# A change to a kernel

A Trainium2 kernel in Tile. Each change is traced through the code before it is run; then its result is given, and at the end why.

## The inputs

From the reference program:

~~~python
kernel_name = 'mk_adaln_d2_jaxref_r4_15f364'
~~~

The reference program's inputs, by name, type and shape:

~~~text
L0_attn_x: float32 [2, 1024, 512]
L0_attn_Wk: float32 [64, 512]
L0_attn_Wv: float32 [64, 512]
L0_attn_Wq: float32 [64, 512]
L0_attn_Wa_w: float32 [64, 512]
L0_attn_Wa_b: float32 [64]
L0_attn_lam: float32 [64]
L0_attn_norm_w: float32 [64]
L0_attn_Wo: float32 [512, 64]
L0_ffn_w_gate_up: float32 [4096, 512]
L0_ffn_w_proj: float32 [512, 2048]
L0_c: float32 [2, 512]
L0_wmod: float32 [512, 3072]
L1_attn_time_decay: float32 [512]
L1_attn_time_first: float32 [512]
L1_attn_time_mix_key: float32 [1, 1, 512]
L1_attn_time_mix_value: float32 [1, 1, 512]
L1_attn_time_mix_receptance: float32 [1, 1, 512]
L1_attn_Wk: float32 [512, 512]
L1_attn_Wv: float32 [512, 512]
L1_attn_Wr: float32 [512, 512]
L1_attn_Wo: float32 [512, 512]
L1_ffn_wq_gate: int32 [1408, 512]
L1_ffn_s_gate: float32 [1408]
L1_ffn_wq_up: int32 [1408, 512]
L1_ffn_s_up: float32 [1408]
L1_ffn_wq_down: int32 [512, 1408]
L1_ffn_s_down: float32 [512]
L1_c: float32 [2, 512]
L1_wmod: float32 [512, 3072]
~~~

## The kernel

This version passes the check below. Parts that the changes do not touch are left out, as marked.

~~~python
from contextlib import ExitStack
import concourse.bass as bass
import concourse.tile as tile
from concourse import mybir
from concourse.masks import make_identity
from concourse._compat import with_exitstack
F32 = mybir.dt.float32
BF16 = mybir.dt.bfloat16
F32R = mybir.dt.float32r
I32 = mybir.dt.int32
AF = mybir.ActivationFunctionType
ALU = mybir.AluOpType
PSUM = bass.MemoryType.PSUM
P = 128
B, S, D = 2, 1024, 512
ND = D // P
TT = 64
NC = S // TT
GT = 2
NG = NC // GT
TG = GT * TT
NTOK = GT * P
GF = 4
NTF = GF * P
LAG = 2
DS = 64
LEVELS = (1, 2, 4, 8, 16, 32)
H0 = 2048
NH0 = H0 // P
H1 = 1408
NH1 = H1 // P
DH = D // 2
MC = 64
LN_EPS = 1e-5
F32_EPS = 1.1920928955078125e-07
@with_exitstack
def block_pair_kernel(ctx: ExitStack, tc: tile.TileContext, a: dict, out: bass.AP):
    nc = tc.nc
    def pool(stack, name, bufs=1, **kw):
        return stack.enter_context(tc.tile_pool(name=name, bufs=bufs, **kw))
# ... lines 41 to 43 left out
    wts = pool(ctx, "wts")
    w0 = pool(ctx, "w0")
    qp = pool(ctx, "qp", bufs=2)
    def ct(shape, name, dt=F32, p=None):
        return (p or const).tile(shape, dt, tag=name, name=name)
# ... lines 49 to 72 left out
    for key, val in (("ln", LN_EPS), ("rms_y", 1e-6), ("rms_h", F32_EPS)):
# ... lines 74 to 77 left out
    def load_x(c0, c1):
        for b in range(B):
            nc.sync.dma_start(
                xs[b * TT:(b + 1) * TT, c0:c1, :],
                a["x"][b, c0 * TT:c1 * TT, :].rearrange("(c t) n -> t c n", t=TT),
            )
    def small_vec(src, name, cols):
        t = ct([P, cols], name)
        nc.sync.dma_start(t, src.rearrange("(c p) -> p c", p=P))
        return t
    def twice(src, name):
        t = ct([P, 1], name)
        for b in range(B):
            nc.sync.dma_start(t[b * DS:(b + 1) * DS, :], src.unsqueeze(1))
        return t
    def cond(layer):
        cT = ct([P, ND, B], f"cT{layer}")
        nc.sync.dma_start(cT, a[f"c{layer}"].rearrange("(k p) b -> p k b", p=P))
        sc = ct([P, ND, B], f"sc{layer}")
        nc.scalar.activation(sc, cT, AF.Sigmoid)
        scp = ct([P, ND, MC], f"scp{layer}")
        nc.vector.memset(scp, 0.0)
        nc.vector.tensor_mul(scp[:, :, 0:B], sc, cT)
        return scp
    def load_wmod(wmp, layer, i, eng):
        halves = []
        for s in range(2):
            wm = wmp.tile([P, ND, DH], F32, tag="wm", name=f"wm{layer}_{i}_{s}", bufs=3)
            c0 = i * D + s * DH
            eng.dma_start(
                wm, a[f"wmod{layer}"][:, c0:c0 + DH].rearrange("(k p) n -> p k n", p=P)
            )
            halves.append(wm)
        return halves
    def mod_rows(wm, psp, tag, scp, name, tmp):
        ps = psp.tile([P, D], F32, tag=tag, name=f"ps_{name}")
        for s in range(2):
            for k in range(ND):
                r = k % 2 * MC
                nc.tensor.matmul(
                    ps[r:r + MC, s * DH:(s + 1) * DH], scp[:, k, :], wm[s][:, k, :],
                    start=(k < 2), stop=(k >= 2),
                )
        rows = tmp.tile([P, D], F32, tag="mrow", name=f"mrow_{name}")
        nc.scalar.copy(rows, ps)
        return rows
    def mod_cols(rows, psp, tag, name, plus_one):
        ps = psp.tile([P, ND, B], F32, tag=tag, name=f"pc_{name}")
        for d in range(ND):
            nc.tensor.matmul(
                ps[:, d, :], rows[:, d * P:(d + 1) * P], pick[:, 0:P:TT], start=True, stop=True
            )
        t = ct([P, ND * B], name)
        nc.vector.tensor_scalar_add(t, ps.rearrange("p d b -> p (d b)"), 1.0 if plus_one else 0.0)
        return t
    def mod_gate(rows, psp, tag, name, p):
        ps = psp.tile([P, D], F32, tag=tag, name=f"pg_{name}")
        nc.tensor.matmul(ps, pick, rows, start=True, stop=True)
        g = ct([P, D], name, p=p)
        mag = work.tile([P, D], F32, tag="mag", name=f"mag_{name}")
        nc.scalar.activation(mag, ps, AF.Abs)
        nc.vector.tensor_scalar_max(mag, mag, 0.25)
        nc.vector.tensor_scalar(g, ps, 0.0, 2.0, ALU.is_ge, ALU.mult)
        nc.vector.scalar_tensor_tensor(g, g, 1.0, mag, ALU.subtract, ALU.mult)
        return g
    def norm_tokens(g, tile_of, name):
        mv = small.tile([P, GF, 2], F32, tag="mvf", name=f"mv_{name}")
        for j in range(GF):
            st = small.tile([P, 6], F32, tag="st", name=f"st_{name}_{j}")
# ... lines 147 to 149 left out
        xns = []
# ... lines 151 to 156 left out
        return xns
    def modulated(xns, pt_of, ht_of, layer, parts, name):
        for d in range(ND):
            pt = pt_of([P, GF, B, TT], f"pt_{name}_{d}")
            for j in range(GF):
                nc.tensor.transpose(
                    pt[:, j].rearrange("p b t -> p (b t)"), xns[j][:, d * P:(d + 1) * P], ident
                )
            if len(parts) == 1:
                htv = parts[0][:, d]
                ht = htv.rearrange("p (j b t) -> p j b t", j=GF, b=B)
            else:
                ht = ht_of([P, GF, B, TT], f"ht_{name}_{d}")
                htv = ht.rearrange("p j b t -> p (j b t)")
            for b in range(B):
                k = d * B + b
                nc.scalar.activation(
                    ht[:, :, b], pt[:, :, b], AF.Identity,
                    scale=mods[f"cb{layer}"][:, k:k + 1], bias=mods[f"sb{layer}"][:, k:k + 1],
                )
            if len(parts) == 2:
                hh, hl = parts
                nc.scalar.copy(hh[:, d], htv)
                eng = nc.vector if d % 2 else nc.gpsimd
                eng.tensor_tensor(hl[:, d], htv, hh[:, d].bitcast(F32), ALU.subtract)
    def residual(c, po, rs, gate, name):
        t = work.tile([P, D], F32, tag="res", name=f"res_{name}_{c}")
        if rs is None:
            nc.vector.tensor_tensor(t, po, gate, ALU.mult)
        else:
            nc.vector.scalar_tensor_tensor(t, po, rs, gate, ALU.mult, ALU.mult)
        nc.gpsimd.tensor_tensor(x[c], x[c], t, ALU.add)
    def rsqrt(src, count, key, n, name):
        r = small.tile([P, n], F32, tag=f"irms_{key}", name=f"rs_{name}")
        nc.vector.tensor_scalar(r, src, 1.0 / count, eps[key], ALU.mult, ALU.add)
        nc.gpsimd.tensor_tensor(r, r, mhalf.to_broadcast([P, n]), ALU.pow)
        return r
    mods = {}
    with ExitStack() as la:
        wgu = [
            wts.tile([P, ND, 2, 4 * P], F32R, tag=f"wa{s}", name=f"wgu{s}") for s in range(4)
# ... lines 198 to 235 left out
        def both(to, weights, moving, start=True, stop=True, **kw):
            for b in range(B):
                rows = slice(b * DS, (b + 1) * DS)
                nc.tensor.matmul(
                    to[rows], weights[rows], moving[rows], start=start, stop=stop, **kw
                )
        def project(g):
            mv = small.tile([P, GT, 2], F32, tag="mv", name=f"mv_a_{g}")
            for j in range(GT):
                st = small.tile([P, 6], F32, tag="st", name=f"st_a_{g}_{j}")
# ... lines 246 to 248 left out
            off = small.tile([P, GT], F32, tag="off", name=f"off_a_{g}")
            nc.vector.scalar_tensor_tensor(off, mv[:, :, 0], -1.0, rstd, ALU.mult, ALU.mult)
            xns = []
            for j in range(GT):
                xn = work.tile([P, D], F32, tag="xn", name=f"xn_a_{g}_{j}", bufs=2)
# ... lines 254 to 257 left out
            hT = proj.tile([P, ND, GT, B, TT], F32, tag="hT", name=f"hTa_{g}")
            for d0 in range(0, ND, 2):
                pt = ps_p.tile([P, 2, GT, B, TT], F32, tag="pp", name=f"pt_a_{g}_{d0}")
# ... lines 261 to 273 left out
            pk = ps_p.tile([P, 3, TG], F32, tag="pp", name=f"pk_{g}")
# ... lines 275 to 282 left out
            sq = proj.tile([P, 2, TG], F32, tag="kqsq", name=f"kqsq_{g}")
            nc.scalar.activation(sq, pk[:, 0:2, :], AF.Square)
            al = proj.tile([P, TG], F32, tag="al", name=f"al_{g}", bufs=2)
            nc.scalar.activation(al, pk[:, 2, :], AF.Tanh, scale=0.5, bias=wab)
            nc.scalar.activation(al, al, AF.Exp, scale=clog, bias=clog)
            pv = ps_p.tile([P, GT, DS], F32, tag="pp", name=f"pv_{g}")
# ... lines 289 to 294 left out
            v = scan.tile([P, GT, DS], F32, tag="v", name=f"v_{g}")
            nc.scalar.copy(v, pv)
            pn = ps_p.tile([P, 2, B], F32, tag="pp", name=f"pn_{g}")
            for i in range(2):
                nc.tensor.matmul(pn[:, i, :], sq[:, i, :], bcols, start=True, stop=True)
            rt = small.tile([P, 2 * B], F32, tag="rt", name=f"rt_{g}")
            nc.vector.tensor_scalar_max(rt, pn.rearrange("p i b -> p (i b)"), 1e-24)
            nc.gpsimd.tensor_tensor(rt, rt, mhalf.to_broadcast([P, 2 * B]), ALU.pow)
            rb = proj.tile([P, 2 * B, DS], F32, tag="rb", name=f"rb_{g}")
            nc.scalar.copy(rb, rt.unsqueeze(2).to_broadcast([P, 2 * B, DS]))
            pr = ps_p.tile([P, 2, TG], F32, tag="pp", name=f"pr_{g}")
# ... lines 306 to 310 left out
            rn = proj.tile([P, 2, TG], F32, tag="rn", name=f"rn_{g}")
            nc.scalar.copy(rn, pr)
            kqr = proj.tile([P, 3, TG], F32, tag="kqr", name=f"kqr_{g}", bufs=2)
# ... lines 314 to 316 left out
        def pairs(g, kqr, al, v):
# ... lines 318 to 320 left out
            kl = pair.tile([P, GT, TT], F32, tag="kl", name=f"kl_{g}", bufs=2)
# ... lines 322 to 325 left out
            pd = ps_g.tile([P, GT, TT], F32, tag="pg", name=f"pd_{g}")
# ... lines 327 to 332 left out
            for h in LEVELS:
                nb = TT // (2 * h)
                ps = ps_g.tile([P, GT, 3, TT // 2], F32, tag="pg", name=f"pg_{g}_{h}")
# ... lines 336 to 358 left out
                nxt = pair.tile([P, GT * nb], F32, tag=f"tot{h}", name=f"tot_{g}_{h}")
                nc.vector.tensor_tensor(nxt, tv[:, :, 0], tv[:, :, 1], ALU.mult)
                tot = nxt
            atot = scan.tile([P, GT], F32, tag="atot", name=f"atot_{g}")
            nc.vector.tensor_copy(atot, tot)
            pe = ps_g.tile([P, GT, 2, TT], F32, tag="pg", name=f"pe_{g}")
# ... lines 365 to 367 left out
            kem = scan.tile([P, GT, 2, TT], F32, tag="kem", name=f"kem_{g}")
            nc.scalar.copy(kem, pe)
            im = pair.tile([P, GT, TT], F32, tag="im", name=f"im_{g}")
# ... lines 371 to 373 left out
            pm2 = ps_g.tile([P, GT, TT], F32, tag="pg", name=f"pm2_{g}")
            for j in range(GT):
                both(pm2[:, j], gmv[:, j, 0], kem[:, j, 1])
            m2 = pair.tile([P, GT, TT], F32, tag="m2", name=f"m2_{g}")
            nc.scalar.copy(m2, pm2)
            pse = ps_g.tile([P, GT, TT], F32, tag="pg", name=f"pse_{g}")
            for j in range(GT):
                both(pse[:, j], m2[:, j], im[:, j])
            inv = scan.tile([P, GT, TT], F32, tag="inv", name=f"inv_{g}")
# ... lines 383 to 385 left out
        def surprise(pe, name):
            t = "_t" if name[-1] == "t" else ""
            sq = step.tile([P, DS], F32, tag=f"sq{t}", name=f"sq_{name}")
            err = step.tile([P, 1], F32, tag=f"err{t}", name=f"err_{name}")
            th = step.tile([P, 1], F32, tag=f"th{t}", name=f"th_{name}")
            nc.scalar.activation(sq, pe, AF.Square, accum_out=err)
            nc.scalar.activation(th, err, AF.Tanh, scale=0.5 / (1.0 + 1e-6))
            return th
        def twice_residual(pu, th, w, name):
            z = "_t" if name[-1] == "t" else ""
            t = step.tile([P, DS], F32, tag=f"rt{z}", name=f"rt_{name}")
            nc.vector.scalar_tensor_tensor(t, w, -2.0, pu, ALU.mult, ALU.add)
            r = step.tile([P, DS], F32, tag=f"r{z}", name=f"r_{name}")
            nc.vector.scalar_tensor_tensor(r, pu, th, t, ALU.mult, ALU.add)
            return r
        def chunk_in(j, ops, name):
            gbv, kqd, kem, inv, atot, v = ops
            h = state[0]
            be = ps_u.tile([P, 2, DS], F32, tag="u", name=f"u_{name}")
            nc.tensor.matmul(
                be, ident, v[:, j].unsqueeze(1).to_broadcast([P, 2, DS]), start=True, stop=True
            )
            for i in range(2):
                both(be[:, i], kqd[:, i, j], h, start=False, skip_group_check=True)
            return be[:, 0], be[:, 1]
        def chunk_out(j, ops, w, yT, ysq, name):
            gbv, kqd, kem, inv, atot, v = ops
            h = state[0]
            ph = ps_c.tile([P, DS], F32, tag="c", name=f"ph_{name}")
            both(ph, kem[:, j, 0], w)
            hn = step.tile([P, DS], F32, tag="h", name=f"h_{name}")
            nc.vector.scalar_tensor_tensor(hn, h, atot[:, j:j + 1], ph, ALU.mult, ALU.add)
            state[0] = hn
            py = ps_o.tile([P, TT], F32, tag="o", name=f"py_{name}")
# ... lines 420 to 425 left out
        def delta_chunk(c, j, ops, yT, ysq):
            gbv, kqd, kem, inv, atot, v = ops
            pu, pe = chunk_in(j, ops, f"{c}")
            b0 = step.tile([P, DS], F32, tag="b0", name=f"b0_{c}")
            nc.vector.tensor_copy(b0, pu)
            pw = ps_c.tile([P, DS], F32, tag="c", name=f"pw_{c}")
            both(pw, inv[:, j], b0)
            wa = step.tile([P, DS], F32, tag="wa", name=f"wa_{c}")
# ... lines 434 to 437 left out
            pd = ps_c.tile([P, DS], F32, tag="c", name=f"pd_{c}")
            both(pd, inv[:, j], r)
            w = step.tile([P, DS], F32, tag="w", name=f"w_{c}")
            nc.vector.scalar_tensor_tensor(w, pd, 0.5, wa, ALU.mult, ALU.add)
            dw = step.tile([P, DS], F32, tag="dw", name=f"dw_{c}")
# ... lines 443 to 447 left out
            for t, to in ((r, miss), (w, size)):
                sq = step.tile([P, DS], F32, tag="sq_t", name=f"sq_{c}_{to.name}")
                nc.scalar.activation(sq, t, AF.Square, accum_out=to[:, c:c + 1])
        def general_chunk(c, j, ops, yT, ysq, gp):
            gbv, kqd, kem, inv, atot, v = ops
            pu, pe = chunk_in(j, ops, f"{c}_g")
            be0 = gp.tile([P, 2, DS], F32, tag="b0", name=f"b0_{c}_g")
            w = gp.tile([P, DS], F32, tag="w", name=f"w_{c}_g")
# ... lines 456 to 458 left out
            with tc.For_i(0, TT):
                be = ps_u.tile([P, 2, DS], F32, tag="u", name=f"u_{c}_s")
# ... lines 461 to 465 left out
                pd = ps_c.tile([P, DS], F32, tag="c", name=f"pd_{c}_s")
# ... lines 467 to 469 left out
        def attention_out(g, yT, ysq, name):
            pss = ps_o.tile([P, GT], F32, tag="o", name=f"pssy_{name}")
            for j in range(GT):
                both(pss[:, j:j + 1], ysq[:, j], ones)
            r = rsqrt(pss, DS, "rms_y", GT, f"y_{name}")
            for j in range(GT):
                po = ps_o.tile([P, D], F32, tag="o", name=f"poa_{name}_{j}")
                both(po, yT[:, j], wo)
                residual(GT * g + j, po, r[:, j:j + 1], mods["ga0"], "a")
        def scan_all(chunk, p, name):
            h = p.tile([P, DS], F32, tag="h", name=f"h_init{name}")
            nc.vector.memset(h, 0.0)
            state[0] = h
            for g in range(NG):
# ... lines 484 to 486 left out
                yT = scan.tile([P, GT, TT], F32, tag="yT", name=f"yT_{g}{name}")
                ysq = scan.tile([P, GT, TT], F32, tag="ysq", name=f"ysq_{g}{name}")
# ... lines 489 to 494 left out
        for key, i, eng in (("sa0", 0, nc.sync), ("ca0", 1, nc.scalar)):
# ... lines 496 to 502 left out
        nc.scalar.activation(clog, clog, AF.Exp, scale=-1.0)
# ... lines 504 to 514 left out
        def ternary(dst, src, psp, tag, name):
            def qt(tag):
                return qp.tile([P, 512], BF16, tag=tag, name=f"{tag}_{name}")
            st = qp.tile([P, 512], F32, tag="qst", name=f"qst_{name}")
# ... lines 519 to 523 left out
            pm = psp.tile([P, 512], F32, tag=tag, name=f"pm_{name}")
# ... lines 525 to 536 left out
        later = [(0, n) for n in ("ga0", "sb0", "cb0", "gb0")]
# ... lines 538 to 552 left out
        def quantize(n):
            for d, s in blocks[:n]:
                ternary(
                    wgu[s % 4][:, d, s // 4, :],
                    a["wgu"][d * P:(d + 1) * P, s * 512:(s + 1) * 512], ps_q, "q", f"gu{d}_{s}",
                )
            del blocks[:n]
# ... lines 560 to 562 left out
        held = ct([P, 1], "held", p=w0a)
        nc.vector.tensor_reduce(held, miss, mybir.AxisListType.X, ALU.add)
        pf = ps_q.tile([1, 1], F32, tag="q", name="pf")
        nc.tensor.matmul(pf, held, ones, start=True, stop=True)
# ... lines 567 to 580 left out
        wpp = pool(ctx, "wpp")
        wp = [wpp.tile([P, 4, D], F32R, tag=f"wp{s}", name=f"wp{s}") for s in range(4)]
        misc = pool(ctx, "ps_mm", bufs=4, space=PSUM)
        ps_o = pool(la, "ps_o", bufs=1, space=PSUM)
        ffn = work = pool(la, "ffn", bufs=2)
        def ffn_norm(g):
            return norm_tokens(g, lambda j: ffn.tile(
                [P, D], F32, tag="xnf", name=f"xn_f_{g}_{j}", bufs=GF
            ), f"f_{g}")
        def ffn_parts(g, xns):
            hh = ffn.tile([P, ND, NTF], F32R, tag="hh", name=f"hh_{g}", bufs=1)
            hl = ffn.tile([P, ND, NTF], F32R, tag="hl", name=f"hl_{g}", bufs=1)
            modulated(
                xns, lambda shape, n: misc.tile(shape, F32, tag="gu", name=n),
                lambda shape, n: ffn.tile(shape, F32, tag="ht", name=n), "0", (hh, hl), f"f_{g}",
            )
            return hh, hl
        def ternary_ffn(g, parts, between):
            acc = ffn.tile([P, NTF], F32, tag="acc", name=f"acc_{g}", bufs=1)
            pos = [
                ps_o.tile([P, D], F32, tag=f"po{j}", name=f"pof_{g}_{j}") for j in range(GF)
            ]
            def project_out(i, *hs):
                for z, part in enumerate(hs):
                    for j in range(GF):
                        nc.tensor.matmul(
                            pos[j], part[:, j * P:(j + 1) * P], wp[i // 4][:, i % 4, :],
                            start=(i == 0 and z == 0), stop=(i == NH0 - 1 and z == 1),
                        )
            hs = []
            for i in range(NH0):
                if g == 0:
                    ternary(
                        wp[i // 4][:, i % 4, :], a["wp"][i * P:(i + 1) * P, :], misc, "gu", f"p{i}"
                    )
                gu = []
                for s in range(2):
                    o = misc.tile([P, NTF], F32, tag="gu", name=f"gu_{g}_{i}_{s}")
                    n = 0
                    for d in range(ND):
                        for part in parts:
                            nc.tensor.matmul(
                                o, wgu[i // 4][:, d, s, (i % 4) * P:(i % 4 + 1) * P],
                                part[:, d],
                                start=(n == 0), stop=(n == 2 * ND - 1),
                            )
                            n += 1
                    gu.append(o)
                sg = ffn.tile([P, NTF], F32, tag="sg", name=f"sg_{g}_{i}")
                nc.scalar.activation(sg, gu[0], AF.Sigmoid)
                nc.vector.tensor_tensor(sg, gu[0], sg, ALU.mult)
                h = sg
                nc.vector.tensor_tensor(h, gu[1], sg, ALU.mult)
                h1 = ffn.tile([P, NTF], F32R, tag="h0h", name=f"h0h_{g}_{i}", bufs=LAG + 1)
                nc.scalar.copy(h1, h)
                h2 = ffn.tile([P, NTF], F32R, tag="h0l", name=f"h0l_{g}_{i}", bufs=LAG + 1)
                nc.gpsimd.tensor_tensor(h2, h, h1.bitcast(F32), ALU.subtract)
                if i == 0:
                    nc.scalar.activation(acc, h, AF.Square)
                else:
                    hq = ffn.tile([P, NTF], F32, tag="hq", name=f"hq_{g}_{i}", bufs=1)
                    nc.scalar.activation(hq, h, AF.Square)
                    nc.gpsimd.tensor_tensor(acc, acc, hq, ALU.add)
                hs.append((h1, h2))
                if i >= LAG:
                    project_out(i - LAG, *hs[i - LAG])
                between(i)
            for i in range(NH0 - LAG, NH0):
                project_out(i, *hs[i])
            pss = misc.tile([P, GF], F32, tag="gu", name=f"pssf_{g}")
            for j in range(GF):
                nc.tensor.matmul(
                    pss[:, j:j + 1], acc[:, j * P:(j + 1) * P], ones, start=True, stop=True
                )
            r = rsqrt(pss, H0, "rms_h", GF, f"h_{g}")
            for j in range(GF):
                residual(GF * g + j, pos[j], r[:, j:j + 1], mods["gb0"], "f")
        parts = ffn_parts(0, ffn_norm(0))
        for g in range(NC // GF):
            later = []
            def between(i):
                if g + 1 < NC // GF:
                    if i == NH0 - 4:
                        later.append(ffn_norm(g + 1))
                    if i == NH0 - 1:
                        later.append(ffn_parts(g + 1, later.pop()))
            ternary_ffn(g, parts, between)
            parts = later[0] if later else None
    HS = 4
    NS = -(-NH1 // HS)
    nsq = NS * ND * 2 + NH1
    isize = ct([P, nsq], "isize")
    nc.vector.memset(isize, 0.0)
    zp = ct([P, 1], "zp")
    nc.vector.memset(zp, -128.0)
    zero = ct([P, 1], "zero")
    nc.vector.memset(zero, 0.0)
    def set_width(s):
        return min(HS, NH1 - s * HS)
    def gate_up(s, dt=F32R, name=""):
        return wts.tile([P, ND, 2, HS * P], dt, tag=f"wa{s}", name=f"wi{s}{name}")
    def down(s, dt=F32R, name=""):
        n = set_width(s)
        if s == NS - 1:
            return ffn.tile([P, n, D], dt, tag="wd", name=f"wdi{s}{name}", bufs=1)
        return wpp.tile([P, n, D], dt, tag=f"wp{s * 3}", name=f"wdi{s}{name}")
    def to_float(t, src, stage, col, junk, name):
        n = t.shape[-1]
        st = stage()[:, 0:n]
        nc.sync.dma_start(st, src)
        nc.scalar.activation(t, st, AF.Identity, bias=zp)
        if junk is not None:
            nc.scalar.activation(
                junk[:, 0:n], t.bitcast(F32), AF.Square, accum_out=isize[:, col:col + 1]
            )
    def convert_gate_up(s, t, stage, junk=None):
        n = set_width(s) * P
        for d in range(ND):
            for z, key in enumerate(("wq_gate", "wq_up")):
                to_float(
                    t[:, d, z, 0:n], a[key][d * P:(d + 1) * P, s * HS * P:s * HS * P + n],
                    stage, (s * ND + d) * 2 + z, junk, f"g{s}_{d}_{z}",
                )
    def convert_down(i, wdi, stage, junk=None):
        to_float(
            wdi[i // HS][:, i % HS], a["wq_down"][i * P:(i + 1) * P, :], stage,
            NS * ND * 2 + i, junk, f"d{i}",
        )
    def int_parts(g, xns, split, name, pt_of, ht_of):
        if split and g % 2:
            hp = wts.tile([P, 2, ND, NTF], F32R, tag="wa3", name=f"hp_{g}{name}")
            hps = [hp[:, z] for z in range(2)]
        else:
            hps = [
                wpp.tile(
                    [P, ND, NTF], F32R if split else F32, tag=f"wp{1 + z}", name=f"hp_{g}_{z}{name}"
                ) for z in range(1 + split)
            ]
        modulated(xns, pt_of, ht_of, "1", hps, f"i_{g}{name}")
        return hps
    wgi, wkvr = [], []
    for s, key in enumerate(("wk1", "wv1", "wr1", "wo1")):
        if s < NS:
            wgi.append(gate_up(s))
        t = wpp.tile([P, ND, D], F32, tag=f"wp{s}", name=f"w1_{key}")
        nc.sync.dma_start(t, a[key].rearrange("(k p) n -> p k n", p=P))
        wkvr.append(t)
    wo1 = wkvr.pop()
    HB = 2 * B
    with ExitStack() as lr:
        pw = pool(lr, "ps_pw", bufs=2, space=PSUM)
        at = pool(lr, "at", bufs=1)
        work = at
        tmix = ct([P, 3, ND], "tmix", p=at)
        for i, n in enumerate(("mk", "mv", "mr")):
            nc.sync.dma_start(tmix[:, i, :], a[n].rearrange("(c p) -> p c", p=P))
        pos = ct([P, ND], "wpos", p=at)
        nc.sync.dma_start(pos, a["td"].rearrange("(c p) -> p c", p=P))
        nc.scalar.activation(pos, pos, AF.Exp)
        decay = ct([P, ND], "decay", p=at)
        nc.vector.tensor_scalar_mul(decay, pos, -1.0)
        first = ct([P, ND], "first", p=at)
        nc.sync.dma_start(first, a["tf"].rearrange("(c p) -> p c", p=P))
        nfirst = ct([P, ND], "nfirst", p=at)
        nc.vector.tensor_scalar_mul(nfirst, first, -1.0)
        dec = ct([P, ND, B, TG + 1], "dec", p=at)
        nc.vector.tensor_copy(
            dec, decay.unsqueeze(2).unsqueeze(3).to_broadcast([P, ND, B, TG + 1])
        )
        nc.vector.memset(dec[:, :, :, 0:1], -2e38)
        s1z = [ct([P, HB, TG + 1], f"s1_{z}", p=at) for z in range(2)]
        for z in range(2):
            nc.gpsimd.memset(s1z[z][:, :, 0:1], 0.0)
        kvt = wts.tile([P, 4 * HS * P * 2], F32, tag="wa3", name="kvt")
        nk, nv = HB * (TG + 1), HB * TG
        keys, vals, recs = [], [], []
        for z in range(2):
            o = z * (nk + 2 * nv)
            keys.append(kvt[:, o:o + nk].rearrange("p (r t) -> p r t", r=HB))
            vals.append(kvt[:, o + nk:o + nk + nv].rearrange("p (r t) -> p r t", r=HB))
            recs.append(
                kvt[:, o + nk + nv:o + nk + 2 * nv].rearrange("p (r t) -> p r t", r=HB)
            )
            nc.gpsimd.memset(keys[z][:, :, 0:1], -1e38)
        stage = kvt[:, 2 * (nk + 2 * nv):2 * (nk + 2 * nv) + HS * P].bitcast(I32)
        hlast = [None]
        mlast, ndlast = [None, None], [None, None]
        def front(g):
            mv = small.tile([P, GT, 2], F32, tag="mv", name=f"mv_w_{g}")
            for j in range(GT):
                st = small.tile([P, 6], F32, tag="st", name=f"st_w_{g}_{j}")
                nc.vector.bn_stats(st, x[GT * g + j])
                nc.vector.bn_aggr(mv[:, j, :], st)
            rstd = rsqrt(mv[:, :, 1], 1.0, "ln", GT, f"w_{g}")
            off = small.tile([P, GT], F32, tag="off", name=f"off_w_{g}")
            nc.vector.scalar_tensor_tensor(off, mv[:, :, 0], -1.0, rstd, ALU.mult, ALU.mult)
            xns = []
            for j in range(GT):
                xn = qp.tile([P, D], F32, tag="qst", name=f"xn_w_{g}_{j}")
                nc.scalar.activation(
                    xn, x[GT * g + j], AF.Identity, scale=rstd[:, j:j + 1], bias=off[:, j:j + 1]
                )
                xns.append(xn)
            hT = at.tile([P, ND * B, TG + 1], F32, tag="hT", name=f"hT_w_{g}", bufs=2)
            if g == 0:
                nc.vector.memset(hT[:, :, 0:1], 0.0)
            else:
                nc.gpsimd.tensor_copy(hT[:, :, 0:1], hlast[0][:, :, TG:TG + 1])
            hlast[0] = hT
            for d0 in range(0, ND, 2):
                pt = misc.tile([P, 2, GT, B, TT], F32, tag="gu", name=f"pt_w_{g}_{d0}")
                for e in range(2):
# ... lines 793 to 798 left out
                    for b in range(B):
                        k = d * B + b
                        nc.scalar.activation(
                            hT[:, k, 1:TG + 1].rearrange("p (j t) -> p j t", j=GT), pt[:, e, :, b],
                            AF.Identity,
                            scale=mods["ca1"][:, k:k + 1], bias=mods["sa1"][:, k:k + 1],
                        )
            diff = at.tile([P, ND * B, TG], F32, tag="diff", name=f"diff_{g}")
            nc.vector.tensor_tensor(diff, hT[:, :, 1:TG + 1], hT[:, :, 0:TG], ALU.subtract)
            for i in range(3):
                xm = []
                for d, tag in enumerate(("q_ab", "q_sg", "q_sc", "q_m")):
                    t = qp.tile([P, B, TG], F32, tag=tag, name=f"xm_{g}_{i}_{d}")
# ... lines 812 to 817 left out
                for z in range(2):
                    ps = misc.tile([P, HB, TG], F32, tag="gu", name=f"pkvr_{g}_{i}_{z}")
# ... lines 820 to 827 left out
                    if i == 0:
                        if g:
                            nc.gpsimd.tensor_copy(
                                keys[z][:, :, 0:1], mlast[z][:, :, TG:TG + 1]
                            )
                        nc.scalar.copy(keys[z][:, :, 1:TG + 1], ps)
                    elif i == 1:
                        nc.scalar.copy(vals[z], ps)
                    else:
                        nc.scalar.activation(recs[z], ps, AF.Exp, scale=-1.0)
        def flat(t):
            return t.rearrange("p r t -> p (r t)")
        def recurrence(g, z, rw):
            k, v, ez = keys[z], vals[z], recs[z]
            name = f"{g}_{z}"
            m = at.tile([P, HB, TG + 1], F32, tag="m", name=f"m_{name}", bufs=2)
            nc.vector.tensor_tensor_scan(
                flat(m), dec[:, 2 * z:2 * z + 2].rearrange("p c b t -> p (c b t)"), flat(k),
                zero, ALU.add, ALU.max,
            )
            dd = at.tile([P, HB, TG], F32, tag="dd", name=f"dd_{name}", bufs=2)
            nc.vector.tensor_tensor(dd, m[:, :, 0:TG], k[:, :, 1:TG + 1], ALU.subtract)
            mlast[z] = m
            s1 = s1z[z]
            sv = at.tile([P, 2, HB, TG + 1], F32, tag="sv", name=f"sv_{name}")
            ee = at.tile([P, 2, HB, TG], F32, tag="ee", name=f"ee_{name}")
            s2 = sv[:, 1, :, 1:TG + 1]
            if g:
                nc.gpsimd.tensor_copy(sv[:, :, :, 0:1], ndlast[z][:, :, :, TG:TG + 1])
            else:
                nc.gpsimd.memset(sv[:, :, :, 0:1], 0.0)
            for to, sign, bias in (
                (s2, 1.0, decay), (s1[:, :, 1:TG + 1], -1.0, pos),
                (ee[:, 1], 1.0, nfirst), (dd, -1.0, first),
            ):
                for c in range(2):
                    rows = slice(c * B, (c + 1) * B)
                    nc.scalar.activation(
                        to[:, rows], dd[:, rows], AF.Relu, scale=sign,
                        bias=bias[:, 2 * z + c:2 * z + c + 1],
                    )
                nc.scalar.activation(to, to, AF.Exp, scale=-1.0)
            nc.vector.tensor_tensor(sv[:, 0, :, 1:TG + 1], s2, v, ALU.mult)
            nd = at.tile([P, 2, HB, TG + 1], F32, tag="nd", name=f"nd_{name}", bufs=2)
            for n in range(2):
                nc.vector.tensor_tensor_scan(
                    flat(nd[:, n]), flat(s1), flat(sv[:, n]), zero, ALU.mult, ALU.add
                )
            ndlast[z] = nd
            nc.vector.tensor_tensor(ee[:, 0], ee[:, 1], v, ALU.mult)
            o = nd[:, :, :, 0:TG]
            nc.vector.tensor_tensor(
                o, o, dd.unsqueeze(1).to_broadcast([P, 2, HB, TG]), ALU.mult
            )
            nc.vector.tensor_tensor(o, o, ee, ALU.add)
            num, den = o[:, 0], o[:, 1]
            nc.vector.scalar_tensor_tensor(den, ez, 1.0, den, ALU.add, ALU.mult)
            nc.vector.reciprocal(den, den)
            nc.vector.tensor_tensor(
                rw[:, 2 * z:2 * z + 2].rearrange("p c b t -> p (c b) t"), num, den, ALU.mult
            )
        def rwkv_out(g, rw):
            for j in range(GT):
                po = pw.tile([P, D], F32, tag="pw", name=f"pow_{g}_{j}")
                for c in range(ND):
                    for b in range(B):
                        nc.tensor.matmul(
                            po[b * TT:(b + 1) * TT], rw[:, c, b, j * TT:(j + 1) * TT],
                            wo1[:, c, :], start=(c == 0), stop=(c == ND - 1),
                        )
                residual(GT * g + j, po, None, mods["ga1"], "w")
        front(0)
        hsg = ct([P, NH1], "hsgate")
        nc.sync.dma_start(hsg, a["s_gate"].rearrange("(c p) -> p c", p=P))
        nc.vector.tensor_scalar_mul(hsg, hsg, 0.5)
        sprod = ct([P, NH1], "sprod")
        nc.sync.dma_start(sprod, a["s_up"].rearrange("(c p) -> p c", p=P))
        nc.vector.tensor_mul(sprod, sprod, hsg)
        gb1 = mods["gb1"]
        sdn = w0.tile([P, D], F32, tag="gb0", name="sdn")
        nc.sync.dma_start(sdn, a["s_down"].unsqueeze(0).to_broadcast([P, D]))
        nc.vector.tensor_mul(gb1, gb1, sdn)
        for g in range(NG):
            rw = at.tile([P, ND, B, TG], F32, tag="rw", name=f"rw_{g}")
            for z in range(2):
                recurrence(g, z, rw)
            if g + 1 < NG:
                front(g + 1)
            rwkv_out(g, rw)
            if g < NS:
                junk = at.tile([P, HS * P], F32, tag="junk", name=f"junk_{g}")
                convert_gate_up(g, wgi[g], lambda: stage, junk)
        xn2 = [
            at.tile([P, 2, D], F32, tag="hT", name=f"xn_i_{j}", bufs=2) for j in range(2)
        ]
        parts = int_parts(
            0, norm_tokens(0, lambda j: xn2[j // 2][:, j % 2], "i_0"), True, "",
            lambda shape, n: misc.tile(shape, F32, tag="gu", name=n),
            lambda shape, n: qp.tile(shape, F32, tag="qst", name=n),
        )
        wdi = [down(0)]
        for i in range(HS):
            junk = at.tile([P, HS * P], F32, tag="junk", name=f"junk_d{i}")
            convert_down(
                i, wdi, (lambda: stage) if i % 2 else
                (lambda: w0.tile([P, D], I32, tag="gb0", name="ist_d")), junk
            )
    lf = ExitStack()
    ps_o = pool(lf, "ps_o1", bufs=1, space=PSUM)
    ffn = pool(lf, "ffn1", bufs=2)
    def int_stage():
        return ffn.tile([P, D], I32, tag="ist", name="ist", bufs=3)
    def gu_tile(shape, n):
        return misc.tile(shape, F32, tag="gu", name=n)
    def ht_tile(shape, n):
        return ffn.tile(shape, F32, tag="ht", name=n)
    def int_norm(g, name):
        return norm_tokens(g, lambda j: ffn.tile(
            [P, D], F32, tag="xnf", name=f"xn_i_{g}_{j}{name}", bufs=GF
        ), f"i_{g}{name}")
    def int_out(g, pos, name):
        for j in range(GF):
            c = GF * g + j
            o = ffn.tile([P, D], F32, tag="oi", name=f"oi_{c}{name}", bufs=GF)
# ... lines 952 to 960 left out
    def int_ffn(g, parts, wgi, wdi, between, name):
        pos = [
            ps_o.tile([P, D], F32, tag=f"po{j}", name=f"poi_{g}_{j}{name}") for j in range(GF)
        ]
        last_part = len(parts) - 1
        def project_out(i, *hs):
            for z, part in enumerate(hs):
                for j in range(GF):
                    nc.tensor.matmul(
                        pos[j], part[:, j * P:(j + 1) * P], wdi[i // HS][:, i % HS, :],
                        start=(i == 0 and z == 0), stop=(i == NH1 - 1 and z == last_part),
                    )
        def project_last(i, *hs):
            for j in range(GF):
                for z, part in enumerate(hs):
                    nc.tensor.matmul(
                        pos[j], part[:, j * P:(j + 1) * P], wdi[i // HS][:, i % HS, :],
                        start=False, stop=(z == last_part),
                    )
        hs = []
        for i in range(NH1):
            gu = []
            for s in range(2):
                o = misc.tile([P, NTF], F32, tag="gu", name=f"gui_{g}_{i}_{s}{name}")
# ... lines 985 to 991 left out
            th = ffn.tile([P, NTF], F32, tag="th", name=f"th_{g}_{i}{name}", bufs=LAG + 2)
# ... lines 993 to 996 left out
            if last_part:
                h1 = ffn.tile([P, NTF], F32R, tag="h0h", name=f"h1h_{g}_{i}", bufs=LAG + 1)
                nc.scalar.copy(h1, h)
                h2 = ffn.tile([P, NTF], F32R, tag="h0l", name=f"h1l_{g}_{i}", bufs=LAG + 1)
# ... lines 1001 to 1011 left out
    NF = NC // GF
    wdi += [down(s) for s in range(1, NS)]
    for g in range(NF):
        later = []
        def between(i):
            if g == 0 and i + HS < NH1:
                junk = ffn.tile([P, D], F32, tag="ist", name=f"junk_e{i}", bufs=3)
                convert_down(i + HS, wdi, int_stage, junk)
            if g + 1 < NF:
                if i == NH1 - 5:
                    later.append(int_norm(g + 1, ""))
                if i == NH1 - 3:
                    later.append(int_parts(
                        g + 1, later.pop(), True, "", gu_tile, ht_tile
                    ))
        int_ffn(g, parts, wgi, wdi, between, "")
        parts = later[0] if later else None
# ... lines 1029 to 1031 left out
    pf = misc.tile([1, 1], F32, tag="gu", name="pfi")
# ... lines 1033 to 1051 left out
_SRC = {
# ... lines 1053 to 1069 left out
def kernel(**inputs):
# ... lines 1071 to 1075 left out
    for short, (name, transposed) in _SRC.items():
# ... lines 1077 to 1083 left out
        args[short] = nc.dram_tensor(
            f"in_{short}", v.shape, mybir.dt.from_np(v.dtype), kind="ExternalInput"
        ).ap()
    out = nc.dram_tensor("out_0", (B, S, D), F32, kind="ExternalOutput").ap()
# ... lines 1088 to 1092 left out
~~~

## The check

Each version is built for the chip and then run in the instruction-level simulator with its race detector on. The run must end, and the outputs must be finite and agree with the reference within bounds. A version can fail by a data race, a semaphore race, a deadlock, NaN or inf, wrong values, a read of memory that it has not written, or a refusal by the build. The simulator fills memory that was never written with NaN and refuses most reads of bytes that still belong to an earlier tile. Tile gives a tile its slot at its first write; tiles of one tag take their slots in the order in which the code first writes them, while other ready work may be reordered; a deadlock over slots is found when the kernel is built.

## Change 1, to the kernel above

~~~diff
--- before.py
+++ after.py
@@ -655,116 +655,84 @@
             r = rsqrt(pss, H0, "rms_h", GF, f"h_{g}")
             for j in range(GF):
                 residual(GF * g + j, pos[j], r[:, j:j + 1], mods["gb0"], "f")
-        parts = ffn_parts(0, ffn_norm(0))
-        for g in range(NC // GF):
-            later = []
-            def between(i):
-                if g + 1 < NC // GF:
-                    if i == NH0 - 4:
-                        later.append(ffn_norm(g + 1))
-                    if i == NH0 - 1:
-                        later.append(ffn_parts(g + 1, later.pop()))
-            ternary_ffn(g, parts, between)
-            parts = later[0] if later else None
-    HS = 4
-    NS = -(-NH1 // HS)
-    nsq = NS * ND * 2 + NH1
-    isize = ct([P, nsq], "isize")
-    nc.vector.memset(isize, 0.0)
-    zp = ct([P, 1], "zp")
-    nc.vector.memset(zp, -128.0)
-    zero = ct([P, 1], "zero")
-    nc.vector.memset(zero, 0.0)
-    def set_width(s):
-        return min(HS, NH1 - s * HS)
-    def gate_up(s, dt=F32R, name=""):
-        return wts.tile([P, ND, 2, HS * P], dt, tag=f"wa{s}", name=f"wi{s}{name}")
-    def down(s, dt=F32R, name=""):
-        n = set_width(s)
-        if s == NS - 1:
-            return ffn.tile([P, n, D], dt, tag="wd", name=f"wdi{s}{name}", bufs=1)
-        return wpp.tile([P, n, D], dt, tag=f"wp{s * 3}", name=f"wdi{s}{name}")
-    def to_float(t, src, stage, col, junk, name):
-        n = t.shape[-1]
-        st = stage()[:, 0:n]
-        nc.sync.dma_start(st, src)
-        nc.scalar.activation(t, st, AF.Identity, bias=zp)
-        if junk is not None:
-            nc.scalar.activation(
-                junk[:, 0:n], t.bitcast(F32), AF.Square, accum_out=isize[:, col:col + 1]
-            )
-    def convert_gate_up(s, t, stage, junk=None):
-        n = set_width(s) * P
-        for d in range(ND):
-            for z, key in enumerate(("wq_gate", "wq_up")):
-                to_float(
-                    t[:, d, z, 0:n], a[key][d * P:(d + 1) * P, s * HS * P:s * HS * P + n],
-                    stage, (s * ND + d) * 2 + z, junk, f"g{s}_{d}_{z}",
-                )
-    def convert_down(i, wdi, stage, junk=None):
-        to_float(
-            wdi[i // HS][:, i % HS], a["wq_down"][i * P:(i + 1) * P, :], stage,
-            NS * ND * 2 + i, junk, f"d{i}",
-        )
-    def int_parts(g, xns, split, name, pt_of, ht_of):
-        if split and g % 2:
-            hp = wts.tile([P, 2, ND, NTF], F32R, tag="wa3", name=f"hp_{g}{name}")
-            hps = [hp[:, z] for z in range(2)]
-        else:
-            hps = [
-                wpp.tile(
-                    [P, ND, NTF], F32R if split else F32, tag=f"wp{1 + z}", name=f"hp_{g}_{z}{name}"
-                ) for z in range(1 + split)
-            ]
-        modulated(xns, pt_of, ht_of, "1", hps, f"i_{g}{name}")
-        return hps
-    wgi, wkvr = [], []
-    for s, key in enumerate(("wk1", "wv1", "wr1", "wo1")):
-        if s < NS:
-            wgi.append(gate_up(s))
-        t = wpp.tile([P, ND, D], F32, tag=f"wp{s}", name=f"w1_{key}")
-        nc.sync.dma_start(t, a[key].rearrange("(k p) n -> p k n", p=P))
-        wkvr.append(t)
-    wo1 = wkvr.pop()
-    HB = 2 * B
-    with ExitStack() as lr:
-        pw = pool(lr, "ps_pw", bufs=2, space=PSUM)
-        at = pool(lr, "at", bufs=1)
-        work = at
-        tmix = ct([P, 3, ND], "tmix", p=at)
+        HS = 4
+        NS = -(-NH1 // HS)
+        nsq = NS * ND * 2 + NH1
+        isize = ct([P, nsq], "isize")
+        nc.vector.memset(isize, 0.0)
+        zp = ct([P, 1], "zp")
+        nc.vector.memset(zp, -128.0)
+        zero = ct([P, 1], "zero")
+        nc.vector.memset(zero, 0.0)
+        def set_width(s):
+            return min(HS, NH1 - s * HS)
+        def gate_up(s, dt=F32R, name=""):
+            return wts.tile([P, ND, 2, HS * P], dt, tag=f"wa{s}", name=f"wi{s}{name}")
+        def down(s, dt=F32R, name=""):
+            n = set_width(s)
+            if s == NS - 1:
+                return ffn.tile([P, n, D], dt, tag="wd", name=f"wdi{s}{name}", bufs=1)
+            return wpp.tile([P, n, D], dt, tag=f"wp{s * 3}", name=f"wdi{s}{name}")
+        def to_float(t, src, stage, col, junk, name):
+            n = t.shape[-1]
+            st = stage()[:, 0:n]
+            nc.sync.dma_start(st, src)
+            nc.scalar.activation(t, st, AF.Identity, bias=zp)
+            if junk is not None:
+                nc.scalar.activation(
+                    junk[:, 0:n], t.bitcast(F32), AF.Square, accum_out=isize[:, col:col + 1]
+                )
+        def convert_gate_up(s, t, stage, junk=None):
+            n = set_width(s) * P
+            for d in range(ND):
+                for z, key in enumerate(("wq_gate", "wq_up")):
+                    to_float(
+                        t[:, d, z, 0:n], a[key][d * P:(d + 1) * P, s * HS * P:s * HS * P + n],
+                        stage, (s * ND + d) * 2 + z, junk, f"g{s}_{d}_{z}",
+                    )
+        def convert_down(i, wdi, stage, junk=None):
+            to_float(
+                wdi[i // HS][:, i % HS], a["wq_down"][i * P:(i + 1) * P, :], stage,
+                NS * ND * 2 + i, junk, f"d{i}",
+            )
+        def int_parts(g, xns, split, name, pt_of, ht_of):
+            if split and g % 2:
+                hp = wts.tile([P, 2, ND, NTF], F32R, tag="wa3", name=f"hp_{g}{name}")
+                hps = [hp[:, z] for z in range(2)]
+            else:
+                hps = [
+                    wpp.tile(
+                        [P, ND, NTF], F32R if split else F32, tag=f"wp{1 + z}", name=f"hp_{g}_{z}{name}"
+                    ) for z in range(1 + split)
+                ]
+            modulated(xns, pt_of, ht_of, "1", hps, f"i_{g}{name}")
+            return hps
+        wkvr = []
+        def load_w1(s):
+            key = ("wk1", "wv1", "wr1", "wo1")[s]
+            t = wpp.tile([P, ND, D], F32, tag=f"wp{s}", name=f"w1_{key}")
+            nc.sync.dma_start(t, a[key].rearrange("(k p) n -> p k n", p=P))
+            wkvr.append(t)
+        HB = 2 * B
+        tmix = ct([P, 3, ND], "tmix")
         for i, n in enumerate(("mk", "mv", "mr")):
             nc.sync.dma_start(tmix[:, i, :], a[n].rearrange("(c p) -> p c", p=P))
-        pos = ct([P, ND], "wpos", p=at)
-        nc.sync.dma_start(pos, a["td"].rearrange("(c p) -> p c", p=P))
-        nc.scalar.activation(pos, pos, AF.Exp)
-        decay = ct([P, ND], "decay", p=at)
-        nc.vector.tensor_scalar_mul(decay, pos, -1.0)
-        first = ct([P, ND], "first", p=at)
-        nc.sync.dma_start(first, a["tf"].rearrange("(c p) -> p c", p=P))
-        nfirst = ct([P, ND], "nfirst", p=at)
-        nc.vector.tensor_scalar_mul(nfirst, first, -1.0)
-        dec = ct([P, ND, B, TG + 1], "dec", p=at)
-        nc.vector.tensor_copy(
-            dec, decay.unsqueeze(2).unsqueeze(3).to_broadcast([P, ND, B, TG + 1])
-        )
-        nc.vector.memset(dec[:, :, :, 0:1], -2e38)
-        s1z = [ct([P, HB, TG + 1], f"s1_{z}", p=at) for z in range(2)]
-        for z in range(2):
-            nc.gpsimd.memset(s1z[z][:, :, 0:1], 0.0)
-        kvt = wts.tile([P, 4 * HS * P * 2], F32, tag="wa3", name="kvt")
-        nk, nv = HB * (TG + 1), HB * TG
-        keys, vals, recs = [], [], []
-        for z in range(2):
-            o = z * (nk + 2 * nv)
-            keys.append(kvt[:, o:o + nk].rearrange("p (r t) -> p r t", r=HB))
-            vals.append(kvt[:, o + nk:o + nk + nv].rearrange("p (r t) -> p r t", r=HB))
-            recs.append(
-                kvt[:, o + nk + nv:o + nk + 2 * nv].rearrange("p (r t) -> p r t", r=HB)
-            )
-            nc.gpsimd.memset(keys[z][:, :, 0:1], -1e38)
-        stage = kvt[:, 2 * (nk + 2 * nv):2 * (nk + 2 * nv) + HS * P].bitcast(I32)
         hlast = [None]
         mlast, ndlast = [None, None], [None, None]
+        keys, vals, recs, stage = [], [], [], []
+        home = []
+        def keys_values():
+            kvt = wts.tile([P, 4 * HS * P * 2], F32, tag="wa3", name="kvt")
+            nk, nv = HB * (TG + 1), HB * TG
+            for z in range(2):
+                o = z * (nk + 2 * nv)
+                keys.append(kvt[:, o:o + nk].rearrange("p (r t) -> p r t", r=HB))
+                vals.append(kvt[:, o + nk:o + nk + nv].rearrange("p (r t) -> p r t", r=HB))
+                recs.append(
+                    kvt[:, o + nk + nv:o + nk + 2 * nv].rearrange("p (r t) -> p r t", r=HB)
+                )
+                nc.gpsimd.memset(keys[z][:, :, 0:1], -1e38)
+            stage.append(kvt[:, 2 * (nk + 2 * nv):2 * (nk + 2 * nv) + HS * P].bitcast(I32))
         def front(g):
             mv = small.tile([P, GT, 2], F32, tag="mv", name=f"mv_w_{g}")
             for j in range(GT):
@@ -781,12 +749,12 @@
                     xn, x[GT * g + j], AF.Identity, scale=rstd[:, j:j + 1], bias=off[:, j:j + 1]
                 )
                 xns.append(xn)
-            hT = at.tile([P, ND * B, TG + 1], F32, tag="hT", name=f"hT_w_{g}", bufs=2)
+            hp, tag, bufs = home or (at, "hT", 2)
+            hT = hp.tile([P, ND * B, TG + 1], F32, tag=tag, name=f"hT_w_{g}", bufs=bufs)
             if g == 0:
                 nc.vector.memset(hT[:, :, 0:1], 0.0)
             else:
-                nc.gpsimd.tensor_copy(hT[:, :, 0:1], hlast[0][:, :, TG:TG + 1])
-            hlast[0] = hT
+                nc.gpsimd.tensor_copy(hT[:, :, 0:1], hlast[0])
             for d0 in range(0, ND, 2):
                 pt = misc.tile([P, 2, GT, B, TT], F32, tag="gu", name=f"pt_w_{g}_{d0}")
                 for e in range(2):
@@ -803,7 +771,13 @@
                             AF.Identity,
                             scale=mods["ca1"][:, k:k + 1], bias=mods["sa1"][:, k:k + 1],
                         )
-            diff = at.tile([P, ND * B, TG], F32, tag="diff", name=f"diff_{g}")
+            if g == 0:
+                hlast[0] = ct([P, ND * B, 1], "hcol")
+                nc.gpsimd.tensor_copy(hlast[0], hT[:, :, TG:TG + 1])
+            else:
+                hlast[0] = hT[:, :, TG:TG + 1]
+            tag = "hl" if home else "diff"
+            diff = hp.tile([P, ND * B, TG], F32, tag=tag, name=f"diff_{g}", bufs=1)
             nc.vector.tensor_tensor(diff, hT[:, :, 1:TG + 1], hT[:, :, 0:TG], ALU.subtract)
             for i in range(3):
                 xm = []
@@ -835,6 +809,53 @@
                         nc.scalar.copy(vals[z], ps)
                     else:
                         nc.scalar.activation(recs[z], ps, AF.Exp, scale=-1.0)
+        def front_early():
+            keys_values()
+            home[:] = (ffn, "hh", 1)
+            front(0)
+        parts = ffn_parts(0, ffn_norm(0))
+        for g in range(NC // GF):
+            later = []
+            def between(i):
+                if g + 1 < NC // GF:
+                    if i == NH0 - 4:
+                        later.append(ffn_norm(g + 1))
+                    if i == NH0 - 1:
+                        later.append(ffn_parts(g + 1, later.pop()))
+                elif i == NH0 - 6:
+                    load_w1(0)
+                    load_w1(1)
+                elif i == NH0 - 2:
+                    load_w1(2)
+                elif i == NH0 - 1:
+                    front_early()
+            ternary_ffn(g, parts, between)
+            parts = later[0] if later else None
+        load_w1(3)
+        wo1 = wkvr.pop()
+        wgi = [gate_up(s) for s in range(NS)]
+    with ExitStack() as lr:
+        home[:] = ()
+        pw = pool(lr, "ps_pw", bufs=2, space=PSUM)
+        at = pool(lr, "at", bufs=1)
+        work = at
+        pos = ct([P, ND], "wpos", p=at)
+        nc.sync.dma_start(pos, a["td"].rearrange("(c p) -> p c", p=P))
+        nc.scalar.activation(pos, pos, AF.Exp)
+        decay = ct([P, ND], "decay", p=at)
+        nc.vector.tensor_scalar_mul(decay, pos, -1.0)
+        first = ct([P, ND], "first", p=at)
+        nc.sync.dma_start(first, a["tf"].rearrange("(c p) -> p c", p=P))
+        nfirst = ct([P, ND], "nfirst", p=at)
+        nc.vector.tensor_scalar_mul(nfirst, first, -1.0)
+        dec = ct([P, ND, B, TG + 1], "dec", p=at)
+        nc.vector.tensor_copy(
+            dec, decay.unsqueeze(2).unsqueeze(3).to_broadcast([P, ND, B, TG + 1])
+        )
+        nc.vector.memset(dec[:, :, :, 0:1], -2e38)
+        s1z = [ct([P, HB, TG + 1], f"s1_{z}", p=at) for z in range(2)]
+        for z in range(2):
+            nc.gpsimd.memset(s1z[z][:, :, 0:1], 0.0)
         def flat(t):
             return t.rearrange("p r t -> p (r t)")
         def recurrence(g, z, rw):
@@ -896,7 +917,6 @@
                             wo1[:, c, :], start=(c == 0), stop=(c == ND - 1),
                         )
                 residual(GT * g + j, po, None, mods["ga1"], "w")
-        front(0)
         hsg = ct([P, NH1], "hsgate")
         nc.sync.dma_start(hsg, a["s_gate"].rearrange("(c p) -> p c", p=P))
         nc.vector.tensor_scalar_mul(hsg, hsg, 0.5)
@@ -916,7 +936,7 @@
             rwkv_out(g, rw)
             if g < NS:
                 junk = at.tile([P, HS * P], F32, tag="junk", name=f"junk_{g}")
-                convert_gate_up(g, wgi[g], lambda: stage, junk)
+                convert_gate_up(g, wgi[g], lambda: stage[0], junk)
         xn2 = [
             at.tile([P, 2, D], F32, tag="hT", name=f"xn_i_{j}", bufs=2) for j in range(2)
         ]
@@ -929,7 +949,7 @@
         for i in range(HS):
             junk = at.tile([P, HS * P], F32, tag="junk", name=f"junk_d{i}")
             convert_down(
-                i, wdi, (lambda: stage) if i % 2 else
+                i, wdi, (lambda: stage[0]) if i % 2 else
                 (lambda: w0.tile([P, D], I32, tag="gb0", name="ist_d")), junk
             )
     lf = ExitStack()
~~~

### Trace

1. The diff, in order.
- FFN tail: the setup block (`HS`, `NS`, `isize`, `zp`, `zero` and the helper functions) moves inside `with ExitStack() as la`, before `parts = ffn_parts(0, ...)`.
- `wkvr` is now filled by `load_w1(s)`, tags `wp0` to `wp3`. `tmix` moves from `at` to const.
- `keys_values()` makes `kvt` (tag `wa3`), its views and `stage`, now a list.
- `front`: `hT` and `diff` come from `home or (at, "hT", 2)`; for `front(0)` that is `ffn` tags `hh` and `hl`. A new const tile `hcol` carries the last column of group 0.
- `between` gains branches for the last group: `load_w1` at i = 10 and 14, `front_early` at i = 15.
- After the loop come `load_w1(3)`, `wo1 = wkvr.pop()` and `wgi`. In `lr`, `home[:] = ()`, `front(0)` is removed, and `stage` becomes `stage[0]`.

2. Branch selection. NC = 1024/64 = 16 and GF = 4, so g runs 0 to 3. For g = 0, 1, 2 the inner `if` holds and the new `elif` arms are skipped. For g = 3, `i == NH0 - 6` is 10, `NH0 - 2` is 14, `NH0 - 1` is 15. Each arm fires once. `later` stays empty, so `parts = None`, and nothing reads it until `int_parts` assigns it.

3. Does `load_w1(0)` or `load_w1(1)` at i = 10 ask for a slot whose old tile has later readers? That could deadlock. `between(10)` follows `project_out(8)`. `wp[0]` serves i = 0..3 and `wp[1]` serves i = 4..7; `project_out(7)` was issued at i = 9. No later line reads either in g = 3, and `ternary` writes `wp` only for g = 0. Both releases depend on earlier matmuls alone. For `load_w1(2)` at i = 14, `wp[2]` holds 8..11 and `project_out(11)` came at i = 13. `load_w1(3)` follows the tail `project_out(14)` and `(15)`, the last readers of `wp[3]`. Sizes: [P, 4, 512] 4-byte elements before and [P, ND=4, 512] F32 after, 8192 B each.

4. `kvt` on `wa3`. The old tile `wgu[3]` is read by gate/up matmuls for i = 12..15. In iteration 15 those are written before `between(i)`, so the memset on `keys[z][:, :, 0:1]` has only earlier instructions to wait for. NS = 3, so `wgi` uses `wa0` to `wa2` and does not claim `wa3`. The next `wa3` tile is `hp` in `int_parts` for g = 1, long after. Extent: nk = 4·129 = 516, nv = 512; 2·(516+1024) = 3080, plus 512 for stage is 3592, within 4096.

5. `hT` on `hh` and `diff` on `hl`, one buffer each. The g = 3 `parts` are last read by the i = 15 gate/up matmuls, already issued; `project_out` reads `h0h`/`h0l` instead. `hT` is 8·129·4 = 4128 B and `diff` 4096 B, inside 8192 B slots. Both are SBUF operands at 4-byte alignment, so no instruction changes legality. The DVE memset of column 0 waits for PE, whose i = 15 matmuls need `gu` banks freed by earlier DVE and ACT work; no cycle.

6. Does anything read `hT` or `diff` of group 0 after the `ffn` pool closes with `la`? Previously `hlast[0] = hT` would have been such a read. Now `hlast[0] = ct([P, ND * B, 1], "hcol")` is filled by `nc.gpsimd.tensor_copy(hlast[0], hT[:, :, TG:TG + 1])` after the activations write columns 1..128. `front(1)` copies `hcol` into its column 0. For g ≥ 1, `hlast[0] = hT[:, :, TG:TG + 1]` is set after the column-0 copy; `at` has two `hT` buffers, so g−1 is live while g is written. At g = 7 the last read is that of g = 6. The shapes [P, 8, 1] agree. Since `front` returns before `la` exits and its results go to `kvt` in `wts`, no printed read outlives the pool.

7. Names. `at` does not exist when `front(0)` runs, but `home` is a nonempty list, so `or` does not evaluate it. `home[:] = ()` precedes `front(1)`. `ffn` is the `la` pool at the call and is stored in `home`; `down` looks up `ffn` when called for the last set, after `ffn1` is bound. The local `tag` is used for `diff` before `enumerate` rebinds it. `stage[0]` is appended by `keys_values()`; `to_float` calls its own parameter. Lines 793-798, 812-817 and 820-827 of `front` are left out; their use of `wkvr` is not visible, though the list holds wk1, wv1, wr1 in order, the same three as before.

8. Inputs of the early front. It reads `x[0]` and `x[1]`, last written by `residual` of FFN group 0; the g = 3 tail touches `x[12..15]`. So values match. The `ca1`/`sa1` columns are made with `ct` in const; no printed line between the old FFN loop and the old `front(0)` writes them, hence they were complete before this region. `tmix` is loaded by DMA ahead, and Tile orders that RAW. `xn` uses `qst`, whose last `ternary` user was in g = 0.

9. PSUM. `misc` has four one-bank buffers and `ps_o` has po0..po3, one bank each: eight. `front(0)` uses only `misc`: `pt` is 2·2·2·64·4 = 2048 B, `pkvr` 4·128·4 = 2048 B. The g = 3, i = 15 `gu` tiles are consumed by the `h` product before `between`. The accumulators `pos[j]` stay open across front's matmuls. Would a start flag there clear their bits? The Trainium skill's PSUM page limits the clear to the bank written, and these banks differ.

10. `recurrence(0, z)` reads `keys`, `vals`, `recs` from `kvt`; `front(1)` overwrites them after both recurrences in trace order, as WAR dependencies. `convert_gate_up(0)` DMAs into the stage region, disjoint from them. `mlast` is used only for g > 0 and is set by `recurrence`.

11. `wo1`: after `load_w1(3)` the list has four entries, and `pop()` returns wo1. `wp3` is next wanted by `down(1)`, after `rwkv_out` ends.

12. Space. Const gains `tmix` (48 B) and `hcol` (32 B), while `at` loses 48 B. The whole total cannot be formed with pools partly left out; the growth is under 0.2 KiB.

13. Weighing. No printed line gives a cycle, a stale read or a changed value. The riskiest new access is group 0's `hT` in the short-lived `hh` slot, with its column needed in `front(1)`; the `hcol` copy closes it. Remaining doubt is the unseen lines of `front` and space. The forecast is a pass.

Verdict before the run: it passes the check (chance of passing: 88 in 100).

### Result

The version passed the check.

## Why change 1 passed

A near version deadlocked:

~~~text
DeadlockException: Deadlock detected!
Tile sdn_9602 (needed by I-9603, InstDMACopy from kernel.py::920) is waiting for a slot of tag 'gb0' of pool 'w0' (bufs=1); all of that tag's slots are held by gb0_957.
Tile kvt_6417 (needed by I-6418, InstMemset from kernel.py::732) is waiting for a slot of tag 'wa3' of pool 'wts' (bufs=1); all of that tag's slots are held by wgu3_101.
Tile wp0_6383 (needed by I-6509, InstTensorTensor from kernel.py::536) is waiting for a slot of tag 'wp0' (without tag= or offset=, a tile's tag is its name) of pool 'wpp' (bufs=1); all of that tag's slots are held by w1_wk1_6403.
[cut]
~~~

From that version to this one (the hunks that bear on the fault; 2 others are left out):

~~~diff
--- before.py
+++ after.py
@@ -708,31 +708,30 @@
             modulated(xns, pt_of, ht_of, "1", hps, f"i_{g}{name}")
             return hps
-        wgi, wkvr = [], []
-        for s, key in enumerate(("wk1", "wv1", "wr1", "wo1")):
-            if s < NS:
-                wgi.append(gate_up(s))
+        wkvr = []
+        def load_w1(s):
+            key = ("wk1", "wv1", "wr1", "wo1")[s]
             t = wpp.tile([P, ND, D], F32, tag=f"wp{s}", name=f"w1_{key}")
             nc.sync.dma_start(t, a[key].rearrange("(k p) n -> p k n", p=P))
             wkvr.append(t)
-        wo1 = wkvr.pop()
         HB = 2 * B
         tmix = ct([P, 3, ND], "tmix")
         for i, n in enumerate(("mk", "mv", "mr")):
             nc.sync.dma_start(tmix[:, i, :], a[n].rearrange("(c p) -> p c", p=P))
-        kvt = wts.tile([P, 4 * HS * P * 2], F32, tag="wa3", name="kvt")
-        nk, nv = HB * (TG + 1), HB * TG
-        keys, vals, recs = [], [], []
-        for z in range(2):
-            o = z * (nk + 2 * nv)
-            keys.append(kvt[:, o:o + nk].rearrange("p (r t) -> p r t", r=HB))
-            vals.append(kvt[:, o + nk:o + nk + nv].rearrange("p (r t) -> p r t", r=HB))
-            recs.append(
-                kvt[:, o + nk + nv:o + nk + 2 * nv].rearrange("p (r t) -> p r t", r=HB)
-            )
-            nc.gpsimd.memset(keys[z][:, :, 0:1], -1e38)
-        stage = kvt[:, 2 * (nk + 2 * nv):2 * (nk + 2 * nv) + HS * P].bitcast(I32)
         hlast = [None]
         mlast, ndlast = [None, None], [None, None]
+        keys, vals, recs, stage = [], [], [], []
         home = []
+        def keys_values():
+            kvt = wts.tile([P, 4 * HS * P * 2], F32, tag="wa3", name="kvt")
+            nk, nv = HB * (TG + 1), HB * TG
+            for z in range(2):
+                o = z * (nk + 2 * nv)
+                keys.append(kvt[:, o:o + nk].rearrange("p (r t) -> p r t", r=HB))
+                vals.append(kvt[:, o + nk:o + nk + nv].rearrange("p (r t) -> p r t", r=HB))
+                recs.append(
+                    kvt[:, o + nk + nv:o + nk + 2 * nv].rearrange("p (r t) -> p r t", r=HB)
+                )
+                nc.gpsimd.memset(keys[z][:, :, 0:1], -1e38)
+            stage.append(kvt[:, 2 * (nk + 2 * nv):2 * (nk + 2 * nv) + HS * P].bitcast(I32))
         def front(g):
             mv = small.tile([P, GT, 2], F32, tag="mv", name=f"mv_w_{g}")
@@ -812,4 +811,5 @@
                         nc.scalar.activation(recs[z], ps, AF.Exp, scale=-1.0)
         def front_early():
+            keys_values()
             home[:] = (ffn, "hh", 1)
             front(0)
@@ -823,8 +823,16 @@
                     if i == NH0 - 1:
                         later.append(ffn_parts(g + 1, later.pop()))
+                elif i == NH0 - 6:
+                    load_w1(0)
+                    load_w1(1)
+                elif i == NH0 - 2:
+                    load_w1(2)
                 elif i == NH0 - 1:
                     front_early()
             ternary_ffn(g, parts, between)
             parts = later[0] if later else None
+        load_w1(3)
+        wo1 = wkvr.pop()
+        wgi = [gate_up(s) for s in range(NS)]
     with ExitStack() as lr:
         home[:] = ()
~~~

The easiest place to break is slot order. The deciding rule is the check's: a tag's tiles get slots in the order of their first writes in the code.

`between` puts `load_w1(0)` and `load_w1(1)` at `NH0 - 6`, after `project_out(7)`, the last reader of `wp[1]`; `wp[0]` ends at `project_out(3)`. `load_w1(2)` at `NH0 - 2` follows `project_out(11)`; `load_w1(3)` follows the loop. `keys_values()` in `front_early` runs after the i = 15 gate/up matmuls, the last readers of `wgu[3]`.

The near version made those first writes during setup, before `ternary_ffn(0)`. `w1_wk1_6403` took `wp0` before `ternary` first wrote `wp[0]`: I-6509 waits for that slot. The readers of wk1 are likely in `front(0)` (its matmul lines are left out), which comes later and writes `keys` in `kvt`. `kvt_6417` at I-6418 waits for `wgu3_101`, whose last readers are FFN matmuls in an FFN that cannot get past I-6509. That closes a cycle. `sdn_9602`, waiting for `gb0_957`, looks downstream: FFN `residual` still reads `mods["gb0"]`. The message is cut, so the full cycle is likely, not printed.

The trace in hindsight. The forecast was right. Steps 3 and 4 decided it: they name the last readers of each `wp` tile and of `wgu[3]` and put the new first writes after them, which is what the near version lacked. The recount agrees: `project_out(8)` at i = 10, `project_out(11)` at i = 13, 3080 + 512 = 3592 of 4096 elements, 4128 and 4096 bytes in 8192-byte slots, eight PSUM banks. Step 7 rested partly on left-out lines of `front`, and step 8 inferred that `ca1`/`sa1` were complete without their writers in print. The result settles both for the checker, and also the space doubt of step 12. A chip run is not run.

To carry over. When a load or memset that takes over a single-slot tag is moved earlier, compare its first write in code order with the old tile's first write and last reader. A tile created early but first written late, as `wp[0]` was, can lose its slot to the newcomer.
